# A change to a kernel

A Trainium2 kernel in raw Bass. Each change is traced through the code before it is run; then its result is given, and at the end why.

## The inputs

From the reference program:

~~~python
kernel_name = 'mk_flamingo_gated_d2_seqx_r8_74b1d4'
~~~

The reference program's inputs, by name, type and shape:

~~~text
x: float32 [4, 256, 256]
itok_BxS_13_99985: int32 [4, 256]
ctx_2048: float32 [4, 256, 256]
g_xattn: float32 [2]
g_ffn: float32 [2]
L0_ffn_w_gate: float32 [1024, 256]
L0_ffn_w_up: float32 [1024, 256]
L0_ffn_w_down: float32 [256, 1024]
L1_xattn_Wq: float32 [256, 2048]
L1_xattn_Wk: float32 [256, 2048]
L1_xattn_Wv: float32 [256, 2048]
L1_xattn_Wo: float32 [2048, 256]
L1_ffn_gate_w: float32 [32, 256]
L1_ffn_gate_bias: float32 [32]
L1_ffn_fc1_w: float32 [128, 256]
L1_ffn_fc2_w: float32 [256, 128]
L1_ffn_w1: float32 [32, 128, 128]
L1_ffn_w2: float32 [32, 128, 128]
L1_ffn_shared_up_w: float32 [512, 256]
L1_ffn_shared_down_w: float32 [256, 512]
~~~

## The kernel

This version passes the check below. Parts that the changes do not touch are left out, as marked.

~~~python
import concourse.bass as bass
from concourse import mybir
from contextlib import ExitStack
def flamingo_two_layer_kernel(nc, x, ids, ctx_t, g_xattn, g_ffn, w_gate_t, w_up_t, w_down_t,
                              w_blocks, w_tail, gate_w_t, gate_bias, fc1_t, fc2_t, ident_in, had_in, cw_scratch, k_scratch, v_scratch, out, batches):
    F32, F32R, BF16, I32 = mybir.dt.float32, mybir.dt.float32r, mybir.dt.bfloat16, mybir.dt.int32
    ALU, ACT, AX = mybir.AluOpType, mybir.ActivationFunctionType, mybir.AxisListType
    P = 128
    T, D = x.shape
    NB = batches
    S = T // NB
    NT = T // P
    DC = D // P
    NG = 2
    GN = NT // NG
    GT = T // NG
    GB = NB // NG
    INTER = w_gate_t.shape[1]
    IC = INTER // P
    NH = 4 * w_blocks.shape[1]
    NU = NG * NH
    E = gate_w_t.shape[1]
    NGRP, TOPG = 4, 2
    EG = E // NGRP
    SI = 4 * P
    SC = SI // P
    NI = NG * E
    LN_EPS, Q_EPS = 1e-5, 1e-5
    ROUTED_SCALE = 2.5
    TOK_PER_EXPERT = 12500 // NB
    ROUND = 12582912.0
    RSQRT_GUESS = float(0x5F3759DF - 2**31)
    QK_SCALE = float(P) ** -0.5
    W_COUNT = float(INTER * D)
    CW_LEAST = 1e-30
    ctx = ExitStack()
    with ctx:
        def sb(name, shape, dt=F32, where=None):
            return (where or ctx).enter_context(nc.sbuf_tensor(name, shape, dt))
        def sem(name):
            return ctx.enter_context(nc.semaphore(name))
# ... lines 42 to 54 left out
        ln_t = sb("ln_t", [P, NT])
        ln_i = sb("ln_i", [P, NT], I32)
        nmax = sb("nmax", [P, GB, 2])
        esum = sb("esum", [P, GB, 2])
        rsum = sb("rsum", [P, GB, 2])
        fc1_raw = sb("fc1_raw", [P, DC, P])
        fc1_hi = sb("fc1_hi", [P, DC, P], F32R)
        fc1_lo = sb("fc1_lo", [P, DC, P], F32R)
        fc2 = sb("fc2", [P, D])
        gw_raw = sb("gw_raw", [P, DC, E])
        gw_hi = sb("gw_hi", [P, DC, E], F32R)
        gw_lo = sb("gw_lo", [P, DC, E], F32R)
        gbias = sb("gbias", [P, E])
        before = sb("before", [P, NGRP, NGRP])
        cwT = [sb(f"cwT{g}", [P, P]) for g in range(NG)]
        early = ExitStack()
        cT_hi = sb("cT_hi", [P, DC, NB * S], F32R, early)
        cT_lo = sb("cT_lo", [P, DC, NB * S], F32R, early)
        kv_w_hi = [sb(f"kv_w_hi{i}", [P, 4 * D], F32R, early) for i in range(2)]
# ... lines 74 to 77 left out
        def head_weights(q, where):
            wq_hi[q] = sb(f"wq_hi{q}", [P, 4 * D], F32R, where)
            wq_lo[q] = sb(f"wq_lo{q}", [P, 4 * D], F32R, where)
            wo_hi[q] = sb(f"wo_hi{q}", [P, 4 * D], F32R, where)
            wo_lo[q] = sb(f"wo_lo{q}", [P, 4 * D], F32R, where)
        head_weights(1, early)
        region = ExitStack()
# ... lines 85 to 121 left out
        region = ExitStack()
# ... lines 123 to 137 left out
        region = ExitStack()
        def keep(*tensors):
            for t in tensors:
                n = 1
                for d in t.shape[1:]:
                    n *= d
                sb("under_" + t.name, [P, n], F32, region)
# ... lines 145 to 171 left out
        cwv = sb("cwv", [P, GN * E], F32, router)
        cwy = sb("cwy", [P, GN * E], F32, router)
        cwt = sb("cwt", [P, GN * E], F32, router)
        router.close()
        keep(wo_hi[0], wo_lo[0])
        e_r = [sb(f"e_r{i}", [P, GT], F32, region) for i in range(2)]
        e_hi = [sb(f"e_hi{i}", [P, GT], F32R, region) for i in range(3)]
        e_lo = [sb(f"e_lo{i}", [P, GT], F32R, region) for i in range(3)]
        e_sq = [sb(f"e_sq{i}", [P, GT], F32, region) for i in range(2)]
        yl = [sb(f"yl{g}", [P, GT], F32, region) for g in range(NG)]
        ex_hi, ex_lo = [None] * 2, [None] * 2
        ex_hi[0] = sb("ex_hi0", [P, 4 * D], F32R, region)
        ex_lo[0] = sb("ex_lo0", [P, 4 * D], F32R, region)
        for q in (2, 3):
            keep(wq_hi[q], wq_lo[q], wo_hi[q], wo_lo[q])
        xl_hi[1] = sb("xl_hi1", [P, GT], F32R, region)
        xl_lo[1] = sb("xl_lo1", [P, GT], F32R, region)
        ex_hi[1] = sb("ex_hi1", [P, 4 * D], F32R, region)
        ex_lo[1] = sb("ex_lo1", [P, 4 * D], F32R, region)
        e_hi.append(sb("e_hi3", [P, GT], F32R, region))
        e_lo.append(sb("e_lo3", [P, GT], F32R, region))
        region.close()
        ps = ctx.enter_context(nc.psum_tensor("ps", [P, 8, 512], F32))
        ld_const, ld_had, ld_ids, ld_gates = sem("ld_const"), sem("ld_had"), sem("ld_ids"), sem("ld_gates")
        ld_ctx = [sem(f"ld_ctx{g}") for g in range(NG)]
        ld_x = [sem(f"ld_x{g}") for g in range(NG)]
        ld_w = [sem(f"ld_w{i}") for i in range(3)]
        ld_small = sem("ld_small")
        ld_blk = [sem(f"ld_blk{i}") for i in range(2)]
        ld_k = [sem(f"ld_k{i}") for i in range(2)]
        ld_v = [sem(f"ld_v{i}") for i in range(2)]
# ... lines 203 to 238 left out
            sem("su_filled"), sem("su_relu"), sem("su_hi_done"), sem("su_taken"), sem("s_done"))
        sd_added = sem("sd_added")
        ln_counted, ln_ready = sem("ln_counted"), sem("ln_ready")
        sc_done, sbias_done, gtop_done, masked_done, left_done, wsel_done, wden_done = (
            sem("sc_done"), sem("sbias_done"), sem("gtop_done"), sem("masked_done"), sem("left_done"), sem("wsel_done"), sem("wden_done"))
        cw_ready, cwT_filled, cwT_done = sem("cw_ready"), sem("cwT_filled"), sem("cwT_done")
        up_filled, root_done, e_hi_done, e_sq_done, down_done = (
            sem("up_filled"), sem("root_done"), sem("e_hi_done"), sem("e_sq_done"), sem("down_done"))
        low_by_pool, low_by_dve = sem("low_by_pool"), sem("low_by_dve")
        yl_done, y4_filled, y4_taken = sem("yl_done"), sem("y4_filled"), sem("y4_taken")
        block = ctx.enter_context(nc.Block())
        Q_BANK, S_BANK, P_BANK, O_BANK, Y_BANK = [0, 1], [2, 3], [4, 5], 1, [6, 7]
        Y0_PAIR = [6, 0, 2, 6, 0, 2, 6, 0]
        UP_BANK = [2, 3, 4, 5]
        BLOCKS = [("K", 0), ("V", 0), ("K", 1), ("V", 1), ("K", 2), ("Q", 0), ("K", 3), ("O", 0), ("V", 2), ("Q", 1), ("V", 3),
                  ("O", 1), ("V", 0), ("Q", 2), ("K", 1), ("O", 2), ("V", 1), ("Q", 3), ("K", 2), ("V", 2), ("O", 3),
                  ("K", 3), ("V", 3), ("S", 0), ("D", 0)] + [("E", q) for q in range(E // 4)]
        STEP_OF_BLOCK = {0: 10, 1: 11, 2: 12, 3: 13, 4: 14, 5: 15, 7: 16, 8: 17, 9: 18, 11: 19, 12: 20, 13: 21, 15: 22,
                         22: 23, 24: 24, 27: 25, 30: 26, 31: 27}
        UNIT_OF_BLOCK = {0: 28, 4: 29, 6: 30, 9: 31, 10: 32}
        LOW_UNIT_OF_BLOCK = {1: 28, 4: 29, 6: 30, 9: 31, 10: 32}
        TASK_IN_STEP = {"m11": ("M", 0), "e11": ("M", 1), "e22": ("N", 0), "m23": ("N", 1), "e23": ("L", 0), "m24": ("X", 0),
                        "e24": ("U", 0), "m25": ("U", 1), "e25": ("U", 2), "m26": ("U", 3), "e30": ("C", 0)}
        TASK_IN_UNIT = {6: ("N", 0), 8: ("N", 1), 10: ("L", 0), 11: ("X", 0), 13: ("U", 0), 15: ("U", 1), 17: ("U", 2), 19: ("U", 3),
                        23: ("C", 0)}
        SHARED_DOWN = {3: (0, 0), 4: (0, 1), 5: (0, 2), 9: (0, 3), 61: (1, 0), 62: (1, 1), 63: (1, 2)}
        def result_at(n):
            return (0, slice(0, D)) if n == NT - 1 else (Y_BANK[n % GN // 2], slice(n % 2 * D, (n % 2 + 1) * D))
        def low_on_pool(i):
            return i in (1, 3, 6, 8, 10, 12, 27, 29, 31) if i < E else i % 3 == 1
        def lows(i, on_pool):
            return sum(low_on_pool(k) == on_pool for k in range(i + 1))
        UNITS, SLOT, SLOT_ENDS = [], {}, {}
# ... lines 272 to 278 left out
        NF = len(UNITS)
        FILLS = {"s0": 3, "s1": 1, "a11": 1, "y2": 1, "y6": 4, "u0": 2, "g1": 1, "u1": 3, "f0": 3, "g2": 1, "f1": 2, "d4": 0, "d5": 1, "c6": 1, "d6": 2}
        FRONT_UNITS = sum(FILLS.values())
# ... lines 282 to 284 left out
        FILL_AT = {}
        for key, n in FILLS.items():
            FILL_AT[key] = range(sum(map(len, FILL_AT.values())), sum(map(len, FILL_AT.values())) + n)
        def fills(key):
            return FILL_AT.get(key, ())
        def fill_bank(k):
            if k in FILL_AT["y2"] or k in FILL_AT["y6"]:
                return 4 + k % 2
            if k < FRONT_UNITS:
                return k % 2
            key = slots[k - FRONT_UNITS]
            return 5 if key == "e0" else 1 if key[0] == "m" else 0
        def units_of(u, what):
            g, quad = u // NH, u % NH // 4
            return [k for k, (kind, q, n, half, j) in enumerate(UNITS)
                    if kind == what and q == quad and half == g and (kind == "V" or n == u % 4)]
        def is_raw(u, what):
            return units_of(u, what)[0] < FRONT_UNITS
        def raws(u, what):
            return sum(is_raw(v, what) for v in range(u + 1))
        def stores_into(b, k):
            return sum(1 if i < FRONT_UNITS else 2 for i in range(b, k + 1, 4))
        STAGES = [("G", 0), ("U", 0), ("H", 2), ("C", 3), ("F", 1), ("D", 3)]
        FFN = [("Q", 0)]
# ... lines 309 to 346 left out
        def _(sp):
            def load_context(g):
                s = slice(g * GT, (g + 1) * GT)
                sp.dma_start(cT_raw[:, :, s], ctx_t[:, s].rearrange("(c p) n -> p c n", p=P)).then_inc(ld_ctx[g], 16)
            def load_block(j):
                kind, quad = BLOCKS[j]
                if j >= 2:
                    sp.wait_ge(blk_done, j - 1)
                src = w_blocks["KVQO".index(kind), quad] if kind in "KVQO" else w_tail["SDE".index(kind) + quad]
                sp.dma_start(blk_raw[j % 2][:, :], src).then_inc(ld_blk[j % 2], 16)
# ... lines 357 to 363 left out
            sp.dma_start(ids_col[:, :], ids.rearrange("(n p) -> p n", p=P),
                         allow_slow_non_contiguous=True).then_inc(ld_ids, 16)
            sp.dma_start(gl[:, 0:2], g_xattn.rearrange("(a t) -> a t", a=1).broadcast_to([P, 2])).then_inc(ld_gates, 16)
            sp.dma_start(gl[:, 2:4], g_ffn.rearrange("(a t) -> a t", a=1).broadcast_to([P, 2])).then_inc(ld_gates, 16)
# ... lines 368 to 373 left out
            sp.dma_start(gw_raw[:, :, :], gate_w_t.rearrange("(c p) n -> p c n", p=P)).then_inc(ld_small, 16)
            sp.dma_start(fc2[:, :], fc2_t).then_inc(ld_small, 16)
            sp.dma_start(gbias[:, :], gate_bias.rearrange("(a t) -> a t", a=1).broadcast_to([P, E])).then_inc(ld_small, 16)
            def store(key):
# ... lines 378 to 430 left out
            def store_weights(g):
                sp.wait_ge(cwT_done, g + 1)
                for j in range(GN):
                    sp.dma_start(scratch[:, g, j, :], cwT[g][j * E:(j + 1) * E, :]).then_inc(cw_stored, 16)
                sp.wait_ge(cw_stored, 16 * GN * (g + 1))
            def load_row(i):
                g, e = i // E, i % E
                if i >= 4:
                    sp.wait_ge(root_done, i - 3)
                sp.dma_start(cw_row[i % 4][:, :], cw_scratch[e:e + 1, g * GT:(g + 1) * GT].broadcast_to([P, GT])).then_inc(ld_cw[i % 4], 16)
# ... lines 441 to 452 left out
                        load_row(i)
            def store_out(g, n0, n1):
                t0, t1 = g * GN + n0, g * GN + n1
                sp.wait_ge(y4_taken, t1)
                sp.dma_start(out[t0 * P:t1 * P, :].rearrange("(n p) d -> p n d", p=P), xr[:, t0:t1, :]).then_inc(out_stored, 16)
            for i in range(4, NI):
                if i == E:
                    store_weights(1)
                load_row(i)
                if i - 4 in UNIT_OF_BLOCK and UNIT_OF_BLOCK[i - 4] + 1 < len(BLOCKS):
                    load_block(UNIT_OF_BLOCK[i - 4] + 1)
                if i == E + 14:
                    store_out(0, 0, GN)
            store_out(1, 0, 2)
            store_out(1, 2, 3)
            store_out(1, 3, GN)
            sp.wait_ge(out_stored, 16 * 4)
        @block.gpsimd
        def _(pool):
            steps = [0]
            def own(ins):
                steps[0] += 1
                ins.then_inc(pool_step, 1)
                pool.wait_ge(pool_step, steps[0])
            nc.gpsimd.memset(ones[:, :], 1.0).then_inc(set_up, 1)
            def block_low(j):
                pool.wait_ge(blk_hi_done, j + 1)
                hi, lo = block_parts(j)
                nc.gpsimd.tensor_tensor(lo[:, :], blk_raw[j % 2][:, :], hi[:, :].bitcast(F32), ALU.subtract).then_inc(blk_done, 1)
            def key_low(u):
                if u < NU and is_raw(u, "K"):
                    pool.wait_ge(k_hi_done, raws(u, "K"))
                    k = k_hl[u % 2]
                    nc.gpsimd.tensor_tensor(k[:, 1, :], k[:, 1, :].bitcast(F32), k[:, 0, :].bitcast(F32), ALU.subtract).then_inc(k_done, 1)
            def value_low(u):
                if u < NU and is_raw(u, "V"):
                    pool.wait_ge(v_hi_done, raws(u, "V"))
                    v = v_hl[u % 2]
                    nc.gpsimd.tensor_tensor(v[:, 1, :], v[:, 1, :].bitcast(F32), v[:, 0, :].bitcast(F32), ALU.subtract).then_inc(v_done, 1)
            pool.wait_ge(blk_hi_done, 1)
            for n in range(4):
# ... lines 494 to 500 left out
            for i in range(3):
# ... lines 502 to 505 left out
                own(nc.gpsimd.tensor_scalar(wraw[i][:, :], wraw[i][:, :], ROUND + 1.0, ROUND - 1.0, ALU.min, ALU.max))
                nc.gpsimd.tensor_scalar(wq8[i][:, :], wraw[i][:, :], -ROUND, 1.0, ALU.add, ALU.mult).then_inc(w_ternary, 1)
            nc.gpsimd.memset(before[:, :, :], 0.0).then_inc(set_up, 1)
            pool.wait_ge(set_up, 2)
            for a in range(1, NGRP):
                last = nc.gpsimd.memset(before[:, a, 0:a], 1.0)
            last.then_inc(set_up, 1)
            pool.wait_ge(ld_small, 64)
            nc.gpsimd.tensor_copy(gw_hi[:, :, :], gw_raw[:, :, :])
            own(nc.gpsimd.tensor_copy(fc1_hi[:, :, :], fc1_raw[:, :, :]))
            nc.gpsimd.tensor_tensor(gw_lo[:, :, :], gw_raw[:, :, :], gw_hi[:, :, :].bitcast(F32), ALU.subtract)
            nc.gpsimd.tensor_tensor(fc1_lo[:, :, :], fc1_raw[:, :, :], fc1_hi[:, :, :].bitcast(F32), ALU.subtract).then_inc(small_split, 1)
            pool.wait_ge(scales_ready, 1)
            block_low(2)
            block_low(3)
            for n in range(NT):
                pool.wait_ge(inner_done, n + 1)
                if n:
                    pool.wait_ge(fly_done, n)
                half = INTER // 2
                src = inner[:, n % 2, :]
                nc.gpsimd.tensor_tensor(fly[:, 0:half], src[:, 0:half], src[:, half:INTER], ALU.add)
                nc.gpsimd.tensor_tensor(fly[:, half:INTER], src[:, 0:half], src[:, half:INTER], ALU.subtract).then_inc(fly_step, 1)
                pool.wait_ge(fly_step, n + 1)
                f = fly[:, :].rearrange("p (a two c) -> p a two c", a=2, two=2)
                d = src.rearrange("p (a two c) -> p a two c", a=2, two=2)
                nc.gpsimd.tensor_tensor(d[:, :, 0], f[:, :, 0], f[:, :, 1], ALU.add)
                nc.gpsimd.tensor_tensor(d[:, :, 1], f[:, :, 0], f[:, :, 1], ALU.subtract).then_inc(fly_done, 1)
                if n == 0:
                    block_low(4)
# ... lines 536 to 547 left out
            def normalise(u, b):
                pool.wait_ge(rsum_done, GB * u + b + 1)
                nc.gpsimd.tensor_tensor(probs[:, b, :, :], probs[:, b, :, :],
                                        rsum[:, b, :].unsqueeze(2).to_broadcast([P, 2, S]), ALU.mult).then_inc(probs_done, 1)
            def shared_low(n):
                pool.wait_ge(su_taken, n + 1)
                nc.gpsimd.tensor_tensor(s_lo[:, n % SC, :], s_sq[:, n % 2, :], s_hi[:, n % SC, :].bitcast(F32), ALU.subtract)\
                    .then_inc(s_done, 1)
            G = nc.gpsimd
            def newton(v, y, t):
                own(G.tensor_tensor(t, y, y, ALU.mult))
                own(G.tensor_tensor(t, t, v, ALU.mult))
                own(G.tensor_scalar(t, t, 0.5, -1.5, ALU.mult, ALU.add))
                return G.tensor_tensor(y, t, y, ALU.mult)
            def norm_factors(g, n):
                c = slice(g * GN, (g + 1) * GN)
                v, y, t = ln_v[:, c], ln_y[:, c], ln_t[:, c]
                pool.wait_ge(ln_counted, n)
                own(G.tensor_scalar(v, mv[:, c, 1], LN_EPS, None, ALU.add))
                own(G.tensor_scalar(y.bitcast(I32), v.bitcast(I32), -0.5, RSQRT_GUESS, ALU.mult, ALU.add))
                own(newton(v, y, t))
                own(newton(v, y, t))
                newton(v, y, t).then_inc(ln_ready, 1)
            def biased(g):
                pool.wait_ge(sc_done, g + 1)
                G.tensor_tensor(sbias[:, :, :], sc[:, :, :], gbias[:, :].unsqueeze(1).to_broadcast([P, GN, E]), ALU.add)\
                    .then_inc(sbias_done, 1)
# ... lines 575 to 590 left out
                def per_group(m):
                    return m[:, :, :].rearrange("p n q -> p (n q)").unsqueeze(2).to_broadcast([P, GN * NGRP, EG])
                def by_group(m):
                    return m[:, :, :].rearrange("p n (q k) -> p (n q) k", k=EG)
# ... lines 595 to 597 left out
            def choose(g):
                pool.wait_ge(left_done, g + 1)
                own(G.tensor_tensor(sel[:, :, :], masked[:, :, :], left[:, :, :], ALU.subtract))
                own(G.tensor_scalar(sel[:, :, :], sel[:, :, :], 0.0, None, ALU.is_gt))
                G.tensor_tensor(wsel[:, :, :], sel[:, :, :], sc[:, :, :], ALU.mult).then_inc(wsel_done, 1)
            def roots_begin(g):
                pool.wait_ge(wden_done, g + 1)
                own(G.tensor_tensor(cw[:, :, :], wsel[:, :, :], wden[:, :].unsqueeze(2).to_broadcast([P, GN, E]), ALU.mult))
                own(G.tensor_scalar(cwv[:, :], cw_flat, CW_LEAST, None, ALU.max))
                own(G.tensor_scalar(cwy[:, :].bitcast(I32), cwv[:, :].bitcast(I32), -0.5, RSQRT_GUESS, ALU.mult, ALU.add))
            def roots_step():
                own(newton(cwv[:, :], cwy[:, :], cwt[:, :]))
            def roots_end():
                G.tensor_tensor(cw_flat, cw_flat, cwy[:, :], ALU.mult).then_inc(cw_ready, 1)
# ... lines 612 to 644 left out
            def expert_low(i):
                if i >= NI or not low_on_pool(i):
                    return
                pool.wait_ge(e_sq_done, i + 1)
                if i == 3:
                    pool.wait_ge(y2_filled, 2 * NG)
                if i >= 4:
                    pool.wait_ge(down_done, i - 3)
                nc.gpsimd.tensor_tensor(e_lo[i % 4][:, :], e_sq[i % 2][:, :], e_hi[i % 4][:, :].bitcast(F32), ALU.subtract)\
                    .then_inc(low_by_pool, 1)
# ... lines 655 to 679 left out
        def _(act):
            def norm_hi(k, g, bank):
                act.wait_ge(hT_filled, k * NG + g + 1)
                nc.scalar.activation(hT_hi[:, :, g * GT:(g + 1) * GT], ps[:, bank:bank + 2, :], ACT.Copy).then_inc(hT_hi_done, 1)
            def block_high(j):
                act.wait_ge(ld_blk[j % 2], 16 * (j // 2 + 1))
                if j in SLOT:
                    earlier = [m for m in SLOT if m < j and SLOT[m] == SLOT[j]]
                    if earlier:
                        act.wait_ge(kv_filled, SLOT_ENDS[earlier[-1]])
                elif BLOCKS[j][0] == "S":
                    act.wait_ge(kv_filled, NF)
                elif j >= UNIT_OF_BLOCK[0]:
                    act.wait_ge(y2_filled, 4)
                nc.scalar.activation(block_parts(j)[0][:, :], blk_raw[j % 2][:, :], ACT.Copy).then_inc(blk_hi_done, 1)
            def take(key):
                for k in fills(key):
                    act.wait_ge(kv_filled, k + 1)
                    if k >= 4:
                        act.wait_ge(kv_stored[k % 4], 16 * stores_into(k % 4, k - 1))
                    if k < FRONT_UNITS:
                        nc.scalar.activation(kv_out[k % 4][:, :].bitcast(F32), ps[:, fill_bank(k), :], ACT.Copy).then_inc(kv_taken, 1)
                    else:
                        nc.scalar.activation(kv_hi[k % 4][:, :], ps[:, fill_bank(k), :], ACT.Copy).then_inc(kv_hi_done, 1)
# ... lines 704 to 714 left out
            def sum_weight(i):
                act.wait_ge(ld_w[i], 16)
                return nc.scalar.activation(wq8[i][:, :], wraw[i][:, :], ACT.Abs, accum_out=wsum[:, i:i + 1])
            def first_expert(g):
                act.wait_ge(a_filled, NB * g + 1)
                nc.scalar.activation(a_sel[:, g, :, :], ps[:, 2:4, :], ACT.Copy).then_inc(a_first_copied, 1)
# ... lines 721 to 730 left out
            for g in range(NG):
# ... lines 732 to 737 left out
                act.wait_ge(z_ready, g + 1)
                nc.scalar.activation(z_hi[:, g, :, :], a_sel[:, g, :, :], ACT.Copy).then_inc(z_hi_done, 1)
            take("y2")
            take("y6")
            block_high(2)
            def tokens_back(g):
                act.wait_ge(q1T_filled, g + 1)
                b = pair_of["Q", g]
                nc.scalar.activation(qT[:, g, :, :], ps[:, b:b + 2, :], ACT.Copy, bias=-ROUND).then_inc(q1T_done, 1)
            def key_high(u):
                if u < NU and is_raw(u, "K"):
                    act.wait_ge(ld_k[u % 2], 16 * (u // 2 + 1))
                    nc.scalar.activation(k_hl[u % 2][:, 0, :], k_hl[u % 2][:, 1, :].bitcast(F32), ACT.Copy).then_inc(k_hi_done, 1)
            def value_high(u):
                if u < NU and is_raw(u, "V"):
                    act.wait_ge(ld_v[u % 2], 16 * (u // 2 + 1))
                    nc.scalar.activation(v_hl[u % 2][:, 0, :], v_hl[u % 2][:, 1, :].bitcast(F32), ACT.Copy).then_inc(v_hi_done, 1)
            def query_high(u):
                act.wait_ge(q_filled, u + 1)
                nc.scalar.activation(qT_hi[u % 2][:, :], ps[:, Q_BANK[u == 1], :], ACT.Copy, scale=QK_SCALE).then_inc(q_hi_done, 1)
            tokens_back(0)
            for i in range(NT + 3):
# ... lines 760 to 770 left out
                if 0 <= i - 3 < NT:
                    act.wait_ge(q2T_filled, i - 2)
                    b = pair_of["C", i - 3]
                    nc.scalar.activation(q2T[:, :, :], ps[:, b:b + 2, :], ACT.Copy, bias=-ROUND).then_inc(q2T_done, 1)
                if 0 <= i - 1 < NT:
                    act.wait_ge(fT_filled, i)
                    b = pair_of["F", i - 1]
                    nc.scalar.activation(fT_hi[:, :, :], ps[:, b:b + 2, :], ACT.Copy).then_inc(fT_hi_done, 1)
                if i == 1:
                    take("f0")
# ... lines 781 to 807 left out
            def exponent(u, b):
                act.wait_ge(max_done, GB * u + b + 1)
                for t in range(2):
                    last = nc.scalar.activation(probs[:, b, t, :], ps[:, S_BANK[b], t * S:(t + 1) * S], ACT.Exp,
                                                bias=nmax[:, b, t:t + 1], accum_out=esum[:, b, t:t + 1])
                last.then_inc(exp_done, 1)
            def probs_high(u, b):
                act.wait_ge(p_filled, GB * u + b + 1)
                nc.scalar.activation(pT_hi[:, b, :, :].rearrange("p k q -> p (k q)"), ps[:, P_BANK[b], :], ACT.Copy).then_inc(p_hi_done, 1)
            def output_high(u):
                act.wait_ge(o_filled, u + 1)
                nc.scalar.activation(oT_hi[u % 2][:, :], ps[:, O_BANK, :], ACT.Copy).then_inc(o_hi_done, 1)
            def norm_chunk_high(g, c, bank, n):
                act.wait_ge(hT_filled, n)
                nc.scalar.activation(hT_hi[:, c, g * GT:(g + 1) * GT], ps[:, bank, :], ACT.Copy).then_inc(hT_hi_done, 1)
            def logits_exp(g, bank):
                act.wait_ge(logit_filled, g + 1)
                nc.scalar.activation(sc[:, :, :].rearrange("p n e -> p (n e)"), ps[:, bank, 0:GN * E], ACT.Exp, scale=-1.0)\
                    .then_inc(logit_exp, 1)
            def latent_high(g, bank):
                act.wait_ge(xl_filled, g + 1)
                if g == 0:
                    for b in range(4):
                        act.wait_ge(kv_stored[b], 16 * stores_into(b, NF - 1))
                nc.scalar.activation(xl_hi[g][:, :], ps[:, bank, :], ACT.Copy).then_inc(xl_hi_done, 1)
            def shared_high(n):
                act.wait_ge(su_relu, n + 1)
                if n >= SC:
                    act.wait_ge(sd_added, GN)
                nc.scalar.activation(s_hi[:, n % SC, :], s_sq[:, n % 2, :], ACT.Square).then_inc(su_hi_done, 1)
                nc.scalar.activation(s_sq[:, n % 2, :], s_sq[:, n % 2, :], ACT.Square).then_inc(su_taken, 1)
            def weights_back(g, bank):
                act.wait_ge(cwT_filled, g + 1)
                nc.scalar.activation(cwT[g][:, :], ps[:, bank, 0:P], ACT.Copy).then_inc(cwT_done, 1)
            def take_task(g, task, bank):
                kind, n = task
                if kind == "M":
                    norm_chunk_high(1, n, bank, 2 * NG + n)
                elif kind == "N":
                    norm_chunk_high(g, n, bank, 2 * NG + 2 + 2 * g + n)
                elif kind == "L":
                    logits_exp(g, bank)
                elif kind == "X":
                    latent_high(g, bank)
                elif kind == "C":
                    weights_back(g, bank)
# ... lines 854 to 878 left out
            def expert_square(i):
# ... lines 880 to 888 left out
                if i >= 2 and low_on_pool(i - 2):
                    act.wait_ge(low_by_pool, lows(i - 2, True))
                nc.scalar.activation(e_sq[i % 2][:, :], e_r[i % 2][:, :], ACT.Square).then_inc(e_sq_done, 1)
            for i in range(3):
                expert_square(i)
            for i in range(NI):
                expert_square(i + 3)
                if i in TASK_IN_UNIT:
                    take_task(1, TASK_IN_UNIT[i], 1)
                if i in (15, 17, 19, 21):
                    shared_high(SC + (i - 15) // 2)
                if i == E + 1:
                    act.wait_ge(down_done, E)
                    nc.scalar.activation(yl[0][:, :], ps[:, 0, :], ACT.Copy).then_inc(yl_done, 2)
                if i in UNIT_OF_BLOCK:
                    block_high(UNIT_OF_BLOCK[i])
            act.wait_ge(down_done, NI)
            for half in range(2):
                s = slice(half * 2 * P, (half + 1) * 2 * P)
                nc.scalar.activation(yl[1][:, s], ps[:, 1, s], ACT.Copy).then_inc(yl_done, 1)
        @block.vector
        def _(dve):
            steps = [0]
            V = nc.vector
            def own(ins):
                steps[0] += 1
                ins.then_inc(dve_step, 1)
                dve.wait_ge(dve_step, steps[0])
            def stats(n):
                return V.bn_stats(st[:, n, :], xr[:, n, :])
            def factors_begin(t0, t1):
                for n in range(t0, t1):
                    last = V.bn_aggr(mv[:, n, :], st[:, n, :])
                own(last)
                v, y = ln_v[:, t0:t1], ln_y[:, t0:t1]
                own(V.tensor_scalar(v, mv[:, t0:t1, 1], LN_EPS, None, ALU.add))
                own(V.tensor_scalar(ln_i[:, t0:t1], v.bitcast(I32), 1, None, ALU.logical_shift_right))
                own(V.tensor_scalar(y.bitcast(I32), ln_i[:, t0:t1], -1.0, RSQRT_GUESS, ALU.mult, ALU.add))
            def newton(t0, t1, count):
                v, y, t = ln_v[:, t0:t1], ln_y[:, t0:t1], ln_t[:, t0:t1]
                for _ in range(count):
                    own(V.scalar_tensor_tensor(t, y, 0.5, y, ALU.mult, ALU.mult))
                    own(V.tensor_tensor(t, t, v, ALU.mult))
                    own(V.scalar_tensor_tensor(y, t, 1.5, y, ALU.subtract, ALU.mult))
            def factors(t0, t1):
                factors_begin(t0, t1)
                newton(t0, t1, 3)
            def scaled(g):
                for n in range(g * GN, (g + 1) * GN):
                    last = V.tensor_scalar(h[:, n, :], xr[:, n, :], mv[:, n, 0:1], ln_y[:, n:n + 1], ALU.subtract, ALU.mult)
                return last
            def norm(g, counted=0):
                for n in range(g * GN + counted, (g + 1) * GN):
                    last = stats(n)
                own(last)
                factors(g * GN, (g + 1) * GN)
                return scaled(g)
            def norm_lo(k, g, bank):
                dve.wait_ge(hT_hi_done, k * NG + g + 1)
                s = slice(g * GT, (g + 1) * GT)
                V.tensor_tensor(hT_lo[:, :, s], ps[:, bank:bank + 2, :], hT_hi[:, :, s].bitcast(F32), ALU.subtract).then_inc(hT_done, 1)
            def context_low(g):
                s = slice(g * GT, (g + 1) * GT)
                dve.wait_ge(ctx_hi_done, g + 1)
                V.tensor_tensor(cT_lo[:, :, s], cT_raw[:, :, s], cT_hi[:, :, s].bitcast(F32), ALU.subtract).then_inc(ctx_done, 1)
            context_low(0)
            dve.wait_ge(ld_x[0], 16)
# ... lines 956 to 959 left out
            for c, (hi_done, done) in enumerate(((first_hi_done, first_T_done), (hT_hi_done, hT_done))):
                dve.wait_ge(hi_done, 1)
                V.tensor_tensor(hT_lo[:, c, 0:GT], ps[:, 6 + c, :], hT_hi[:, c, 0:GT].bitcast(F32), ALU.subtract).then_inc(done, 1)
                if c == 0:
                    stats(GN + 2)
# ... lines 965 to 974 left out
            def gates_and_means():
                dve.wait_ge(tanh_done, 1)
                own(V.tensor_scalar(tgm[:, :, :], tgm[:, :, :], tg[:, 0:1], None, ALU.mult))
                dve.wait_ge(wtot_filled, 1)
                own(V.tensor_scalar(wmean[:, :], ps[:, 7, 0:3], 1.0 / W_COUNT, Q_EPS, ALU.mult, ALU.max))
                V.tensor_scalar(fdown[:, :], wmean[:, 2:3], tg[:, 2:3], 1.0 / 128.0, ALU.mult, ALU.mult)
                V.reciprocal(wscale[:, :], wmean[:, :]).then_inc(wscale_done, 1)
            for g in range(NG):
# ... lines 983 to 999 left out
                dve.wait_ge(z_hi_done, g + 1)
                V.tensor_tensor(z_lo[:, g, :, :], a_sel[:, g, :, :], z_hi[:, g, :, :].bitcast(F32), ALU.subtract).then_inc(z_done, 1)
            def add_experts(tiles, counted=None):
                before = {}
# ... lines 1004 to 1036 left out
            def query_low(u):
                dve.wait_ge(q_hi_done, u + 1)
                V.scalar_tensor_tensor(qT_lo[u % 2][:, :], ps[:, Q_BANK[u == 1], :], QK_SCALE, qT_hi[u % 2][:, :].bitcast(F32),
                                       ALU.mult, ALU.subtract).then_inc(q_done, 1)
            def probs_low(u, b):
                dve.wait_ge(p_hi_done, GB * u + b + 1)
                V.tensor_tensor(pT_lo[:, b, :, :].rearrange("p k q -> p (k q)"), ps[:, P_BANK[b], :],
                                pT_hi[:, b, :, :].rearrange("p k q -> p (k q)").bitcast(F32), ALU.subtract).then_inc(p_done, 1)
            def output_low(u):
                dve.wait_ge(o_hi_done, u + 1)
                V.tensor_tensor(oT_lo[u % 2][:, :], ps[:, O_BANK, :], oT_hi[u % 2][:, :].bitcast(F32), ALU.subtract).then_inc(o_done, 1)
            def take_max(u, b):
                dve.wait_ge(s_filled, GB * u + b + 1)
                V.tensor_reduce(nmax[:, b, :], ps[:, S_BANK[b], :].rearrange("p (t k) -> p t k", t=2), AX.X, ALU.max,
                                negate=True).then_inc(max_done, 1)
            def invert_sum(u, b):
                dve.wait_ge(exp_done, GB * u + b + 1)
                V.reciprocal(rsum[:, b, :], esum[:, b, :]).then_inc(rsum_done, 1)
            def add_attention(n):
                dve.wait_ge(y2_filled, n // 2 + 1)
                V.scalar_tensor_tensor(xr[:, n, :], ps[:, Y_BANK[n % GN // 2], (n % 2) * D:(n % 2 + 1) * D], tg[:, 1:2],
                                       xr[:, n, :], ALU.mult, ALU.add).then_inc(y2_taken, 1)
            def count(n):
                dve.wait_ge(y2_taken, n + 1)
                return stats(n)
            def aggregate(g):
                for n in range(g * GN, (g + 1) * GN):
                    last = V.bn_aggr(mv[:, n, :], st[:, n, :])
                last.then_inc(ln_counted, 1)
            def normalise(k, tiles):
                dve.wait_ge(ln_ready, k + tiles[0] // GN)
                for n in tiles:
                    last = V.tensor_scalar(h[:, n, :], xr[:, n, :], mv[:, n, 0:1], ln_y[:, n:n + 1], ALU.subtract, ALU.mult)
                return last
            def fill_low(key):
                for k in fills(key):
                    dve.wait_ge(kv_hi_done, k + 1 - FRONT_UNITS)
                    V.tensor_tensor(kv_out[k % 4][:, :], ps[:, fill_bank(k), :], kv_hi[k % 4][:, :].bitcast(F32),
                                    ALU.subtract).then_inc(kv_split, 1)
            def norm_chunk_low(g, c, bank, n):
                dve.wait_ge(hT_hi_done, n)
                s = slice(g * GT, (g + 1) * GT)
                V.tensor_tensor(hT_lo[:, c, s], ps[:, bank, :], hT_hi[:, c, s].bitcast(F32), ALU.subtract).then_inc(hT_done, 1)
            def latent_low(g, bank):
                dve.wait_ge(xl_hi_done, g + 1)
                V.tensor_tensor(xl_lo[g][:, :], ps[:, bank, :], xl_hi[g][:, :].bitcast(F32), ALU.subtract).then_inc(xl_done, 1)
            def shared_relu(n, bank):
                dve.wait_ge(su_filled, n + 1)
                if n >= 2:
                    dve.wait_ge(s_done, n - 1)
                elif n == 0:
                    for b in range(4):
                        dve.wait_ge(kv_stored[b], 16 * stores_into(b, NF - 1))
                V.tensor_scalar(s_sq[:, n % 2, :], ps[:, bank, :], 0.0, None, ALU.max).then_inc(su_relu, 1)
            def scores_of_experts(g):
                dve.wait_ge(logit_exp, g + 1)
                flat = sc[:, :, :].rearrange("p n e -> p (n e)")
                own(V.tensor_scalar(flat, flat, 1.0, None, ALU.add))
                V.reciprocal(flat, flat).then_inc(sc_done, 1)
            def best_of_groups(g, tiles):
                dve.wait_ge(sbias_done, g + 1)
                for n in tiles:
                    for q in range(NGRP):
                        last = V.max(gtop[:, n * NGRP + q, :], sbias[:, n, q * EG:(q + 1) * EG])
                return last
            def best_experts(g):
                dve.wait_ge(masked_done, g + 1)
                for n in range(GN):
                    last = V.max(top8[:, n, :], masked[:, n, :])
                own(last)
                for n in range(GN):
                    last = V.match_replace(left[:, n, :], top8[:, n, :], masked[:, n, :], -3.4e38)
                last.then_inc(left_done, 1)
            def weight_sum(g):
                dve.wait_ge(wsel_done, g + 1)
                own(V.tensor_reduce(wden[:, :], wsel[:, :, :], AX.X, ALU.add))
                own(V.reciprocal(wden[:, :], wden[:, :]))
                V.scalar_tensor_tensor(wden[:, :], wden[:, :], ROUTED_SCALE - 1.0, wden[:, :], ALU.mult, ALU.add).then_inc(wden_done, 1)
# ... lines 1115 to 1137 left out
            for i in range(NT + 3):
# ... lines 1139 to 1160 left out
                if 0 <= i - 1 < NT:
# ... lines 1162 to 1164 left out
                    V.tensor_tensor(fT_lo[:, :, :].rearrange("p c t -> p (c t)"), ps[:, b:b + 2, :].rearrange("p a n -> p (a n)"),
                                    fT_hi[:, :, :].rearrange("p c t -> p (c t)").bitcast(F32), ALU.subtract).then_inc(fT_done, 1)
                if 0 <= i - 3 < NT:
                    n = i - 3
# ... lines 1169 to 1242 left out
            def root(i):
                if i >= NI:
                    return
                dve.wait_ge(up_filled, i + 1)
                dve.wait_ge(ld_cw[i % 4], 16 * (i // 4 + 1))
                if i >= 2:
                    dve.wait_ge(e_sq_done, i - 1)
                V.scalar_tensor_tensor(e_r[i % 2][:, :], ps[:, UP_BANK[i % 4], :], 0.0, cw_row[i % 4][:, :],
                                       ALU.max, ALU.mult).then_inc(root_done, 1)
            def expert_low(i):
                if i >= NI or low_on_pool(i):
                    return
                dve.wait_ge(e_sq_done, i + 1)
                if i >= 4:
                    dve.wait_ge(down_done, i - 3)
                V.tensor_tensor(e_lo[i % 4][:, :], ps[:, UP_BANK[i % 4], :], e_hi[i % 4][:, :].bitcast(F32), ALU.subtract)\
                    .then_inc(low_by_dve, 1)
            def add_result(n):
                dve.wait_ge(y4_filled, n // 2 + 1 if n < NT - 1 else NT // 2 + 1)
                bank, s = result_at(n)
                V.scalar_tensor_tensor(xr[:, n, :], ps[:, bank, s], tg[:, 3:4],
                                       xr[:, n, :], ALU.mult, ALU.add).then_inc(y4_taken, 1)
            for i in range(3):
                root(i)
                if i >= 1:
                    expert_low(i - 1)
            for i in range(NI):
# ... lines 1270 to 1292 left out
                    normalise(2, range(GN + 2, NT)).then_inc(h_ready, 1)
                elif i == 11:
                    scores_of_experts(1)
                elif i == 12:
                    best_of_groups(1, range(GN)).then_inc(gtop_done, 1)
                elif i == 15:
                    best_experts(1)
                elif i == 17:
                    weight_sum(1)
                elif i == E + 5:
                    add_result(0)
                    add_result(1)
                elif i == E + 6:
                    add_result(2)
                    add_result(3)
            for n in range(GN, NT):
                add_result(n)
        @block.tensor
        def _(pe):
            mm = nc.tensor.matmul
            def product(dst, lhs, rhs, first=True, last=True, check=True):
                (l_hi, l_lo), (r_hi, r_lo) = lhs, rhs
                kw = {} if check else {"skip_group_check": True}
                mm(dst, l_lo, r_hi, start=first, stop=False, **kw)
                mm(dst, l_hi, r_lo, start=False, stop=False, **kw)
                return mm(dst, l_hi, r_hi, start=False, stop=last, **kw)
            def both(hi, lo, *at):
                return hi[at], lo[at]
            A = slice(None)
            def transpose_norm(k, g, bank):
                pe.wait_ge(h_ready, k * NG + g + 1)
                for c in range(DC):
                    for j in range(GN):
                        last = nc.tensor.transpose(ps[:, bank + c, j * P:(j + 1) * P], h[:, g * GN + j, c * P:(c + 1) * P], ident)
                    if k == 0 and g == 0 and c == 0:
                        last.then_inc(first_T_filled, 1)
                last.then_inc(hT_filled, 1)
# ... lines 1330 to 1367 left out
            def query(u):
                g, quad, n = u // NH, u % NH // 4, u % 4
                pe.wait_ge(hT_done, 2 * NG + 1 if g else NG + 1)
                pe.wait_ge(blk_done, BLOCKS.index(("Q", quad)) + 1)
                if u < 2:
                    pe.wait_ge(kv_taken, FRONT_UNITS)
# ... lines 1374 to 1399 left out
            def probs_back(u, b):
                pe.wait_ge(probs_done, GB * u + b + 1)
                if u:
                    pe.wait_ge(p_done, GB * (u - 1) + b + 1)
                else:
                    wait_freed(last_user[4])
                    pe.wait_ge(kv_split, FILL_AT["e0"][-1] + 1 - FRONT_UNITS)
                for k in range(2):
                    for t in range(2):
                        last = nc.tensor.transpose(ps[:, P_BANK[b], k * S + t * P:k * S + (t + 1) * P],
                                                   probs[:, b, t, k * P:(k + 1) * P], ident)
                last.then_inc(p_filled, 1)
            def output(u, b):
# ... lines 1413 to 1427 left out
                if b == GB - 1:
                    last.then_inc(o_filled, 1)
            def add_head(u, half):
                head, quad = u % NH, u % NH // 4
                if head == 0:
                    if u == 0:
                        wait_freed(last_user[6])
                    else:
                        pe.wait_ge(y2_taken, 2 * (half + 1))
                pe.wait_ge(blk_done, BLOCKS.index(("O", quad)) + 1)
                pe.wait_ge(o_done, u + 1)
                at = slice(u % 4 * D, (u % 4 + 1) * D)
# ... lines 1440 to 1449 left out
            def wait_freed(user):
                done = user[1] + 1
                if user[0] == "N":
                    done += NG
                pe.wait_ge(freed[user[0]], done)
# ... lines 1455 to 1519 left out
            for g in range(NG):
                if g:
                    pe.wait_ge(hT_done, 2)
                for e in range(NB):
# ... lines 1524 to 1542 left out
                    if g == 0 and e == 3:
                        pe.wait_ge(set_up, 1)
                        pe.wait_ge(wsum_done, 1)
                        pe.wait_ge(hT_done, 2)
                        mm(ps[:, 7, 0:3], ones[:, :], wsum[:, :], start=True, stop=True).then_inc(wtot_filled, 1)
                    if g == 1 and e == 1:
                        fill_units("a11")
# ... lines 1550 to 1617 left out
            def step_task(key):
                if key in TASK_IN_STEP:
                    u = int(key[1:])
                    if key[0] == "e":
                        pe.wait_ge(q_done, min(u + 3, NU))
                    else:
                        pe.wait_ge(o_done, u - 1)
                    do_task(0, TASK_IN_STEP[key], 1 if key[0] == "m" else 0)
            def expert_weights(i, second):
                e = i % E
                j = BLOCKS.index(("E", e // 4))
                at = second * 4 * P + e % 4 * P
                return j, both(*block_parts(j), A, slice(at, at + P))
            def up(i):
# ... lines 1632 to 1638 left out
                if i >= 4:
                    pe.wait_ge(root_done, i - 3)
                    if not low_on_pool(i - 4):
                        pe.wait_ge(low_by_dve, lows(i - 4, False))
                elif i < 2:
                    pe.wait_ge(exp_done, GB * (NU - 1) + i + 1)
                else:
                    pe.wait_ge(p_done, GB * (NU - 1) + i - 1)
                product(ps[:, UP_BANK[i % 4], :], w, both(xl_hi[g], xl_lo[g], A, A)).then_inc(up_filled, 1)
            def down(i):
                g = i // E
                if i == 0:
                    pe.wait_ge(q_done, NU)
                elif i == E:
                    pe.wait_ge(cwT_done, NG)
                j, w = expert_weights(i, 1)
                pe.wait_ge(low_by_pool if low_on_pool(i) else low_by_dve, lows(i, low_on_pool(i)))
                product(ps[:, g, :], w, both(e_hi[i % 4], e_lo[i % 4], A, A), i % E == 0, i % E == E - 1, check=False).then_inc(down_done, 1)
            def shared_down(g, n):
                j = BLOCKS.index(("D", 0))
                if n == 0:
                    pe.wait_ge(s_done, SC * (g + 1))
                    pe.wait_ge(blk_done, j + 1)
                    if g:
                        pe.wait_ge(y4_taken, GN)
                    else:
                        pe.wait_ge(y2_taken, NT)
                bank, at = result_at(g * GN + n)
                for c in range(SC):
                    last = product(ps[:, bank, at], both(s_hi, s_lo, A, c, slice(n * P, (n + 1) * P)),
                                   both(*block_parts(j), A, slice(c * D, (c + 1) * D)), c == 0 and at.start == 0, False, check=False)
                last.then_inc(sd_added, 1)
            def routed_out(g, n):
                pe.wait_ge(yl_done, 2 * g + n // 2 + 1)
                bank, at = result_at(g * GN + n)
                ends = n % 2 == 1 or g * GN + n == NT - 2
                last = mm(ps[:, bank, at], yl[g][:, n * P:(n + 1) * P], fc2[:, :], start=False, stop=ends, skip_group_check=True)
                if ends:
                    last.then_inc(y4_filled, 1)
            for u in range(NU + 2):
                for b in range(GB):
                    if u < NU:
                        scores(u, b)
                    if 1 <= u <= NU:
                        probs_back(u - 1, b)
                    if b == 0:
# ... lines 1685 to 1717 left out
def kernel(**inputs):
# ... lines 1719 to 1722 left out
    B, S, D = a["x"].shape
    T, P = B * S, 128
    heads = a["L1_xattn_Wq"].shape[1] // P
    def by_head(w):
        return w.reshape(D // P, P, heads // 4, 4, P).transpose(2, 1, 3, 0, 4).reshape(heads // 4, P, 4 * D)
    def by_rows(w):
        return w.reshape(-1, P, w.shape[1]).transpose(1, 0, 2).reshape(P, -1)
    def by_four(w):
        return w.reshape(-1, 4, *w.shape[1:]).transpose(0, 3, 1, 2).reshape(len(w) // 4, P, -1)
# ... lines 1732 to 1758 left out
    args = [nc.dram_tensor(k, v.shape, mybir.dt.from_np(v.dtype), kind="ExternalInput").ap() for k, v in arrays.items()]
    experts = a["L1_ffn_gate_w"].shape[0]
    scratch = nc.dram_tensor("cw_scratch", (experts, T), mybir.dt.float32, kind="Internal").ap()
    k_scratch = nc.dram_tensor("k_scratch", (2, heads, P, 2, T // 2), mybir.dt.float32, kind="Internal").ap()
    v_scratch = nc.dram_tensor("v_scratch", (2, heads, P, 2, T // 2 // P, P), mybir.dt.float32, kind="Internal").ap()
    out = nc.dram_tensor("out", (T, D), mybir.dt.float32, kind="ExternalOutput").ap()
# ... lines 1765 to 1768 left out
~~~

## The check

Each version is built for the chip and then run in the instruction-level simulator with its race detector on. The run must end, and the outputs must be finite and agree with the reference within bounds. A version can fail by a data race, a semaphore race, a deadlock, NaN or inf, wrong values, a read of memory that it has not written, or a refusal by the build. The simulator fills memory that was never written with NaN and refuses most reads of bytes that still belong to an earlier tile. The race detector takes semaphore waits and drains, with what follows from them, as order. Queue order serves between TensorE's matmuls and transposes, except in the row-tile case below; on another engine it does not order a compute instruction's write after an earlier compute instruction's read, whatever the distance. It also counts as data races, when nothing orders them, two engines on one PSUM bank and 32-partition quadrant, reads included; two matmuls from different row tiles of one tiling mode into one bank and quadrant; and two Pool instructions in which different Q7 cores both read or both write the same 16 partitions, the cores being counted from each operand's start partition. A wait on an engine's compute instruction covers its earlier compute instructions. Most reads of SBUF or PSUM bytes last written under another tensor's name are refused, padding included.

## Change 1, to the kernel above

~~~diff
--- before.py
+++ after.py
@@ -61,6 +61,8 @@
         fc1_hi = sb("fc1_hi", [P, DC, P], F32R)
         fc1_lo = sb("fc1_lo", [P, DC, P], F32R)
         fc2 = sb("fc2", [P, D])
+        fc2_hi = sb("fc2_hi", [P, D], F32R)
+        fc2_lo = sb("fc2_lo", [P, D], F32R)
         gw_raw = sb("gw_raw", [P, DC, E])
         gw_hi = sb("gw_hi", [P, DC, E], F32R)
         gw_lo = sb("gw_lo", [P, DC, E], F32R)
@@ -178,7 +180,7 @@
         e_hi = [sb(f"e_hi{i}", [P, GT], F32R, region) for i in range(3)]
         e_lo = [sb(f"e_lo{i}", [P, GT], F32R, region) for i in range(3)]
         e_sq = [sb(f"e_sq{i}", [P, GT], F32, region) for i in range(2)]
-        yl = [sb(f"yl{g}", [P, GT], F32, region) for g in range(NG)]
+        yl_hi = [sb(f"yl_hi{g}", [P, GT], F32R, region) for g in range(NG)]
         ex_hi, ex_lo = [None] * 2, [None] * 2
         ex_hi[0] = sb("ex_hi0", [P, 4 * D], F32R, region)
         ex_lo[0] = sb("ex_lo0", [P, 4 * D], F32R, region)
@@ -190,6 +192,7 @@
         ex_lo[1] = sb("ex_lo1", [P, 4 * D], F32R, region)
         e_hi.append(sb("e_hi3", [P, GT], F32R, region))
         e_lo.append(sb("e_lo3", [P, GT], F32R, region))
+        yl_lo = [sb(f"yl_lo{g}", [P, GT], F32R, region) for g in range(NG)]
         region.close()
         ps = ctx.enter_context(nc.psum_tensor("ps", [P, 8, 512], F32))
         ld_const, ld_had, ld_ids, ld_gates = sem("ld_const"), sem("ld_had"), sem("ld_ids"), sem("ld_gates")
@@ -245,7 +248,7 @@
         up_filled, root_done, e_hi_done, e_sq_done, down_done = (
             sem("up_filled"), sem("root_done"), sem("e_hi_done"), sem("e_sq_done"), sem("down_done"))
         low_by_pool, low_by_dve = sem("low_by_pool"), sem("low_by_dve")
-        yl_done, y4_filled, y4_taken = sem("yl_done"), sem("y4_filled"), sem("y4_taken")
+        yl_hi_done, yl_done, y4_filled, y4_taken = sem("yl_hi_done"), sem("yl_done"), sem("y4_filled"), sem("y4_taken")
         block = ctx.enter_context(nc.Block())
         Q_BANK, S_BANK, P_BANK, O_BANK, Y_BANK = [0, 1], [2, 3], [4, 5], 1, [6, 7]
         Y0_PAIR = [6, 0, 2, 6, 0, 2, 6, 0]
@@ -255,8 +258,9 @@
                   ("K", 3), ("V", 3), ("S", 0), ("D", 0)] + [("E", q) for q in range(E // 4)]
         STEP_OF_BLOCK = {0: 10, 1: 11, 2: 12, 3: 13, 4: 14, 5: 15, 7: 16, 8: 17, 9: 18, 11: 19, 12: 20, 13: 21, 15: 22,
                          22: 23, 24: 24, 27: 25, 30: 26, 31: 27}
-        UNIT_OF_BLOCK = {0: 28, 4: 29, 6: 30, 9: 31, 10: 32}
-        LOW_UNIT_OF_BLOCK = {1: 28, 4: 29, 6: 30, 9: 31, 10: 32}
+        UNIT_OF_BLOCK = {0: 28, 6: 29, 7: 30, 10: 31, 16: 32}
+        LOW_UNIT_OF_BLOCK = {1: 28, 6: 29, 7: 30, 10: 31, 16: 32}
+        LOAD_AT_ROW = {4: 29, 8: 30, 13: 31, 16: 32}
         TASK_IN_STEP = {"m11": ("M", 0), "e11": ("M", 1), "e22": ("N", 0), "m23": ("N", 1), "e23": ("L", 0), "m24": ("X", 0),
                         "e24": ("U", 0), "m25": ("U", 1), "e25": ("U", 2), "m26": ("U", 3), "e30": ("C", 0)}
         TASK_IN_UNIT = {6: ("N", 0), 8: ("N", 1), 10: ("L", 0), 11: ("X", 0), 13: ("U", 0), 15: ("U", 1), 17: ("U", 2), 19: ("U", 3),
@@ -459,8 +463,8 @@
                 if i == E:
                     store_weights(1)
                 load_row(i)
-                if i - 4 in UNIT_OF_BLOCK and UNIT_OF_BLOCK[i - 4] + 1 < len(BLOCKS):
-                    load_block(UNIT_OF_BLOCK[i - 4] + 1)
+                if i in LOAD_AT_ROW:
+                    load_block(LOAD_AT_ROW[i])
                 if i == E + 14:
                     store_out(0, 0, GN)
             store_out(1, 0, 2)
@@ -512,8 +516,10 @@
             last.then_inc(set_up, 1)
             pool.wait_ge(ld_small, 64)
             nc.gpsimd.tensor_copy(gw_hi[:, :, :], gw_raw[:, :, :])
+            nc.gpsimd.tensor_copy(fc2_hi[:, :], fc2[:, :])
             own(nc.gpsimd.tensor_copy(fc1_hi[:, :, :], fc1_raw[:, :, :]))
             nc.gpsimd.tensor_tensor(gw_lo[:, :, :], gw_raw[:, :, :], gw_hi[:, :, :].bitcast(F32), ALU.subtract)
+            nc.gpsimd.tensor_tensor(fc2_lo[:, :], fc2[:, :], fc2_hi[:, :].bitcast(F32), ALU.subtract)
             nc.gpsimd.tensor_tensor(fc1_lo[:, :, :], fc1_raw[:, :, :], fc1_hi[:, :, :].bitcast(F32), ALU.subtract).then_inc(small_split, 1)
             pool.wait_ge(scales_ready, 1)
             block_low(2)
@@ -899,13 +905,13 @@
                     shared_high(SC + (i - 15) // 2)
                 if i == E + 1:
                     act.wait_ge(down_done, E)
-                    nc.scalar.activation(yl[0][:, :], ps[:, 0, :], ACT.Copy).then_inc(yl_done, 2)
+                    nc.scalar.activation(yl_hi[0][:, :], ps[:, 0, :], ACT.Copy).then_inc(yl_hi_done, 2)
                 if i in UNIT_OF_BLOCK:
                     block_high(UNIT_OF_BLOCK[i])
             act.wait_ge(down_done, NI)
             for half in range(2):
                 s = slice(half * 2 * P, (half + 1) * 2 * P)
-                nc.scalar.activation(yl[1][:, s], ps[:, 1, s], ACT.Copy).then_inc(yl_done, 1)
+                nc.scalar.activation(yl_hi[1][:, s], ps[:, 1, s], ACT.Copy).then_inc(yl_hi_done, 1)
         @block.vector
         def _(dve):
             steps = [0]
@@ -1257,6 +1263,10 @@
                     dve.wait_ge(down_done, i - 3)
                 V.tensor_tensor(e_lo[i % 4][:, :], ps[:, UP_BANK[i % 4], :], e_hi[i % 4][:, :].bitcast(F32), ALU.subtract)\
                     .then_inc(low_by_dve, 1)
+            def routed_low(g, half):
+                dve.wait_ge(yl_hi_done, 2 * (g + 1))
+                s = slice(half * 2 * P, (half + 1) * 2 * P)
+                V.tensor_tensor(yl_lo[g][:, s], ps[:, g, s], yl_hi[g][:, s].bitcast(F32), ALU.subtract).then_inc(yl_done, 1)
             def add_result(n):
                 dve.wait_ge(y4_filled, n // 2 + 1 if n < NT - 1 else NT // 2 + 1)
                 bank, s = result_at(n)
@@ -1299,12 +1309,17 @@
                     best_experts(1)
                 elif i == 17:
                     weight_sum(1)
+                elif i == E + 2:
+                    routed_low(0, 0)
+                    routed_low(0, 1)
                 elif i == E + 5:
                     add_result(0)
                     add_result(1)
                 elif i == E + 6:
                     add_result(2)
                     add_result(3)
+            routed_low(1, 0)
+            routed_low(1, 1)
             for n in range(GN, NT):
                 add_result(n)
         @block.tensor
@@ -1672,7 +1687,8 @@
                 pe.wait_ge(yl_done, 2 * g + n // 2 + 1)
                 bank, at = result_at(g * GN + n)
                 ends = n % 2 == 1 or g * GN + n == NT - 2
-                last = mm(ps[:, bank, at], yl[g][:, n * P:(n + 1) * P], fc2[:, :], start=False, stop=ends, skip_group_check=True)
+                last = product(ps[:, bank, at], both(yl_hi[g], yl_lo[g], A, slice(n * P, (n + 1) * P)), both(fc2_hi, fc2_lo, A, A),
+                               False, ends, check=False)
                 if ends:
                     last.then_inc(y4_filled, 1)
             for u in range(NU + 2):
~~~

### Trace

1. Hunks in order.
- `fc2_hi`, `fc2_lo`: new F32R [P, D] tensors in `ctx`.
- `yl` becomes `yl_hi` (F32R), same place in `region`.
- `yl_lo[0..1]`, [P, GT], appended after `e_lo3` in `region`.
- New semaphore `yl_hi_done`.
- `UNIT_OF_BLOCK` and `LOW_UNIT_OF_BLOCK` get later units; new `LOAD_AT_ROW`.
- SP: `load_block` placed by `LOAD_AT_ROW`.
- Pool: copy into `fc2_hi`, subtract into `fc2_lo`.
- ACT: copies of banks 0 and 1 go to `yl_hi`, increment `yl_hi_done`.
- DVE: `routed_low` reads `ps[:, g, s]` and `yl_hi`, writes `yl_lo`, increments `yl_done`.
- DVE calls at `i == E + 2` and after the loop.
- PE: `routed_out` uses the three-matmul `product`.

2. Sizes. `BLOCKS` has 25 fixed entries and block 32 is the last loaded, so E // 4 = 8, E = 32, NI = 64. A bank of 512 columns is copied into GT, so GT = 512, GN = 4, NT = 8. `result_at` puts two D-wide results in a bank, so D = 256. Block 25 + q holds experts 4q to 4q+3.

3. Space. Growth is 2 × 1 KiB for `fc2_*` and 2 × 2 KiB for `yl_lo`. The total cannot be formed, since the allocations are partly left out. `yl_lo` lies above `e_lo3` in an aliased region; which earlier tensors held those bytes is not printed. Its first write comes after `down_done` ≥ 32, which follows `pe.wait_ge(q_done, NU)` in `down(0)`, so attention is largely over. Whether a still-live tensor of the `router` stack lies there is left out. Group 1's routing ends in `cwT_done` = 2, and PE waits for that at `down(E)`, but `routed_low(0, ·)` waits only for `yl_hi_done` 2. SP's `store_weights(1)` waits for `cwT_done` 2 before `load_row(32)`, and DVE's `root(32)` waits for `ld_cw`. With roots issued ahead of the unit, that chain covers `i == 34`.

4. Pool additions. `fc2` is loaded under `ld_small`, and `pool.wait_ge(ld_small, 64)` precedes the copy. The `fc2_hi` copy stands before `own(tensor_copy(fc1_hi))`, whose wait covers earlier Pool instructions, so the `fc2_lo` subtract reads finished data. All operands start at partition 0 with 128 partitions, so each Q7 core stays on its own 16. `small_split` is incremented by the instruction after the `fc2_lo` write. PE reads `fc2_lo` after `yl_done`, downstream of `down(i)` waits on `low_by_pool`, which later Pool instructions raise. Ordered.

5. Bank 0, group 0. ACT: `act.wait_ge(down_done, E)`, copy of `ps[:, 0, :]`, `yl_hi_done` += 2. DVE `routed_low(0, half)` waits for 2·1 = 2, so it reads bank 0 only after ACT has finished. `yl_done` goes to 1, then 2. `routed_out(0, n)` waits `n // 2 + 1`: 1, 1, 2, 2, matching halves 0:256 and 256:512. Its targets are banks 6 and 7, apart from bank 0. The next writer of bank 0 is `result_at(7)`: `SHARED_DOWN` stops at (1, 2), so (1, 3) comes later. By then PE has passed `routed_out(0, 3)` with `yl_done` ≥ 2, since `add_result(3)` at `i == 38` needs it and `shared_down(1, 0)` waits `y4_taken` ≥ 4.

6. Bank 1, group 1. ACT waits `down_done` 64 and copies two halves, `yl_hi_done` 3 then 4. Could DVE read half 0 while ACT reads half 1 in the same bank? The Trainium skill, "PSUM — Partial Sum Buffer", says two engines reading one bank and quadrant collide. `dve.wait_ge(yl_hi_done, 2 * (g + 1))` is 4 for both halves, so both ACT reads are complete. `yl_done` reaches 3 and 4; `routed_out(1, n)` waits 3, 3, 4, 4. PE writes banks 6, 7 and 0 meanwhile, not bank 1.

7. Deadlock on the longer chain? DVE at `i == 34` waits for ACT's unit 33, which needs `expert_square(36)` and `down_done` 32. Of the roots, `expert_square(36)` needs at most `root(36)`. ACT runs three ahead and DVE's prologue issues `root(0..2)`, so `root(36)` falls at DVE unit 33 or so, before the wait; that loop head is left out. The position of `routed_out(0, ·)` on PE is left out too; it must lie after `down(31)` and feed `add_result(0)` at unit 37. If it stands after `down(33)`, DVE's unit 34 needs `up(37)`, normally issued earlier on PE.

8. Accumulation. `product(..., False, ends, check=False)` gives `start=False` on all three matmuls, so the sum adds to what `shared_down` began. It computes lo·hi + hi·lo + hi·hi with F32R operands on both sides. `y4_filled` sits on the last matmul, and matmuls complete in program order.

9. Block loads. Old rule: row 4→29, 8→30, 10→31, 13→32. New: 4→29, 8→30, 13→31, 16→32. `load_block(j)` waits `blk_done` ≥ j − 1, the low of block j − 2.
- Row 4: block 27, done in the attention steps.
- Row 8: block 28, Pool unit 1.
- Row 13: block 29, unit 6.
- Row 16: block 30, unit 7.
The `blk_raw` slot is free each time: the low follows `blk_hi_done`. The `ld_blk[j % 2]` counts are unchanged.

10. Cycles through ACT? `block_high(29)` at ACT unit 6 needs the load after row 4 (`root_done` 1). Block 30 at unit 7 needs row 8 (`root_done` 5). Block 31 at unit 10 needs row 13: `root_done` 10, so `root(9)`, which needs `e_sq_done` 8, issued at ACT unit 4. Block 32 at unit 16 needs row 16: `root(12)`, `e_sq_done` 11, unit 7. All earlier. SP blocks at row 13 until Pool's low of 29, which needs ACT unit 6 (square 9, row 9). At row 16 it needs ACT unit 7 (square 10). Neither needs a later row.

11. Are blocks ready before PE needs them? Block 29 serves `up(16)`, 30 `up(20)`, 31 `up(24)`, 32 `up(28)`. ACT unit 16 has issued square 19, needing `up(19)`, well before `up(28)`. Pool's low of 32 at unit 16 precedes its `expert_low(27)`. Later writes of `block_parts` only relax write-after-read order. The Pool order of lows against group-1 routing tasks is left out; a router task between units 10 and 16 waits on DVE units 11 to 15, which depend on ups below 20.

12. Weighing. No printed line gives a race, a count mismatch or a cycle. The riskiest new access is DVE's read of bank 1 beside ACT's two half copies, closed by `dve.wait_ge(yl_hi_done, 2 * (g + 1))`. The open risks, in order, are 6 KiB more SBUF at the build, aliasing under `yl_lo`, and the unprinted PE and Pool order. The forecast is a pass.

Verdict before the run: it passes the check (chance of passing: 69 in 100).

### Result

The version passed the check. It also gave the right result on a Trainium2 chip.

## Why change 1 passed

A near version failed with a data race:

~~~text
PsumBankConflict: PSUM bank conflict (core 0): DVE READ(ps) and the earlier Activation READ(ps) both use PSUM bank 1, partitions 0-31, and nothing orders them: the earlier instruction is Activation instruction #589 and engine DVE is only synchronized with Activation instructions through #588.
Prior Instruction I-2645 : ACT Activation out=[dt.float32r@yl_hi1_set+256:[[512, 128], [1, 256]]] in=[dt.float32@ps_set+768:[[4096, 128], [1, 256]], 0, 1, 0] func=ActivationFunctionType.Copy  update:S[yl_hi_done]++1
[cut]
~~~

From that version to this one:

~~~diff
--- before.py
+++ after.py
@@ -1265,5 +1265,5 @@
                     .then_inc(low_by_dve, 1)
             def routed_low(g, half):
-                dve.wait_ge(yl_hi_done, 2 * g + half + 1)
+                dve.wait_ge(yl_hi_done, 2 * (g + 1))
                 s = slice(half * 2 * P, (half + 1) * 2 * P)
                 V.tensor_tensor(yl_lo[g][:, s], ps[:, g, s], yl_hi[g][:, s].bitcast(F32), ALU.subtract).then_inc(yl_done, 1)
~~~

The exposed place is PSUM bank 1 at the end. After `act.wait_ge(down_done, NI)`, ACT copies `ps[:, 1, s]` in two halves, taking `yl_hi_done` from 2 to 3, then 4. The new `routed_low` makes DVE a second reader of that bank; before the change only ACT read it there.

The deciding rule is in the Trainium skill, "PSUM — Partial Sum Buffer": two engines on one bank and quadrant collide, reads against reads and disjoint columns included. The message applies the same rule.

`dve.wait_ge(yl_hi_done, 2 * (g + 1))` is 4 for both halves of group 1, so both ACT copies are complete before DVE reads.

The near version's `2 * g + half + 1` is 3 for g = 1, half = 0, which the first copy alone meets. The message names I-2645, which writes `yl_hi1_set+256` from `ps_set+768` (512 + 256: bank 1, columns 256:512), the second copy. DVE is synchronized through #588 but not #589. The DVE read is likely `routed_low(1, 0)` on columns 0:256. Group 0 is safe under either wait, because its single whole-bank copy adds 2 at once. The near version on a chip: not run.

The trace in hindsight. The forecast was right. Step 6 decided it, naming the bank 1 read-read collision and the wait for 4 that closes it. Steps 3 (what lay under `yl_lo`, the SBUF total), 5 (next writer of bank 0), 7 (DVE loop head, position of `routed_out` on PE) and 11 (Pool order) rested on left-out lines or a guess. The pass settles the doubts of step 12: the build found the space, the check refused no access under `yl_lo`, and the unprinted PE and Pool order gave no deadlock with the moved block loads.

To carry over. When a change adds a second engine reading a PSUM bank that another engine evacuates in column pieces, compute the new wait's value and check that it covers the first engine's last access to that bank and quadrant, not only the piece whose data is needed.
